# Graph attention over edge features, with residual add and layer normalisation

A Trainium2 kernel in raw Bass, and a series of changes to it. Each change is traced through the code, then its result is given.

The kernel projects the node features into a key/value table and a query table in DRAM, then walks the edges in chunks of 512, pipelined over five engines. For each chunk GpSimd gathers key/value rows into a ring of eight `kv` slots, and DMAs fill the `q_win`, `dst_b` and `ea` rings. ScalarE builds the one-hot `ohT` and the exponentials, TensorE forms edge projections, queries and per-window sums in PSUM, and VectorE multiplies, reduces and clamps the scores, transposes edges and adds the sums into `accT`. Counting semaphores such as `pe_step`, `score_ready`, `ea_turned`, `ohT_built`, `exp_done` and `msg_ready` order the engines, each compared with a chunk number. A further pass handles chunks whose destinations span more than one window, and a last loop adds the residual and normalises.

## The inputs

The reference program's inputs, by name, type and shape:

~~~text
x: float32 [12500, 96]
src: int32 [412500]
dst: int32 [412500]
edge_attr_96: float32 [412500, 96]
L0_gnn_Wq: float32 [96, 96]
L0_gnn_bq: float32 [96]
L0_gnn_Wk: float32 [96, 96]
L0_gnn_bk: float32 [96]
L0_gnn_We: float32 [96, 96]
L0_gnn_be: float32 [96]
L0_gnn_Wv: float32 [96, 96]
L0_gnn_bv: float32 [96]
~~~

## The kernel

This version passes the check below. Parts that the changes do not touch are left out, as marked.

~~~python
from contextlib import ExitStack
import concourse.bass as bass
from concourse import mybir
ALU = mybir.AluOpType
ACT = mybir.ActivationFunctionType
AX_X = mybir.AxisListType.X
F32 = mybir.dt.float32
BF16 = mybir.dt.bfloat16
I32 = mybir.dt.int32
I16 = mybir.dt.int16
P = 128
HEADS = 8
G = 4
CHUNK = P * G
WIN = 32
WIN_SHIFT = 5
PARTS = 3
SUM_LAG = 5
DEPTH = 4
MSG_RING = 8
OUT_RING = 8
TURN_DST = 9
SQ = 32
SEL = WIN * PARTS
SEL_READ = 106
SEL_LOAD = 102
RING = 8
HALF = RING // 2
EA_RING = 16
EA_GROUP = 8
EA_AHEAD = 12
IDX_RING = 16
IDX_GROUP = 4
IDX_AHEAD = 8
NP = 125
NP16 = 112
BATCH = 4
NOWHERE = -1.0e6
def at_least(engine, sem, value):
    if not (isinstance(value, int) and value <= 0):
        engine.wait_ge(sem, value)
def run_steps(engine, step, chunks, lag, round_values=None, lead=0, unroll=RING, ahead=0):
    rounds = (chunks - 1 - ahead) // unroll
    for s in range(-lead, unroll):
        step(s, s % unroll, None)
    with engine.Fori(1, rounds) as i:
        values = [None] * unroll if round_values is None else round_values(i)
        for u in range(unroll):
            step(i * unroll + u, u, values[u])
    for s in range(rounds * unroll, chunks + lag):
        step(s, s % unroll, None)
def run_batches(engine, step, batches, lag, shift=0, unroll=4):
    rounds = (batches - 1 - shift) // unroll
    for b in range(unroll + shift):
        step(b, b % unroll)
    with engine.Fori(1, rounds) as i:
        for u in range(unroll):
            step(i * unroll + u + shift, (u + shift) % unroll)
    for b in range(rounds * unroll + shift, batches + lag):
        step(b, b % unroll)
def gnn_kernel(nc, x, src, dst, edge_attr, Wq, bq, Wk, bk, We, be, Wv, bv, out):
    N, D = x.shape
    E = src.shape[0]
    HD = D // HEADS
    DA = D + 1
    DZ = D + HEADS
    C = (E + CHUNK - 1) // CHUNK
    FULL = E // CHUNK
    DUP = C * CHUNK - E
    NQ = 115
    NJ = FULL // NQ
    TILES = N // NP
    N_PAD = (N + WIN + P - 1) // P * P
    QSCALE = float(HD) ** -0.5
    EPS_LN = 1e-5
    assert NQ * NJ == FULL and FULL == C - 1 and NP * TILES == N
    BATCHES = TILES // BATCH
    assert TILES % BATCH == 0 and BATCHES % 4 == 1 and 1 << WIN_SHIFT == WIN
    assert N_PAD < 1 << 15 and SEL <= P
    assert G * D + WIN <= 512 and D % SQ == 0 and P % SQ == 0 and BATCH * max(DZ, NP) <= 512 and NQ * G <= 512 and BATCH % 2 == 0
    kv_dram = nc.dram_tensor("kv_table", (N, 2 * D), F32)
    q_dram = nc.dram_tensor("q_table", (N_PAD * PARTS, D), BF16)
    dst16_dram = nc.dram_tensor("dst_by_chunk", (C * CHUNK,), I16)
    base_dram = nc.dram_tensor("chunk_base", (C,), I32)
    extra_dram = nc.dram_tensor("chunk_extra_windows", (C,), I32)
    with ExitStack() as ctx:
        def sb(name, shape, dt=F32):
            return ctx.enter_context(nc.sbuf_tensor(name, shape, dt))
        def sem(name):
            return ctx.enter_context(nc.semaphore(name))
# ... lines 91 to 150 left out
        y_stats = sb("y_stats", [P, 2, BATCH, 6])
        mean_var = sb("mean_var", [P, 2, BATCH, 2])
        eps = sb("eps", [P, 1])
        std = sb("std", [P, 2, BATCH])
        std_inv = sb("std_inv", [P, 2, BATCH])
        shift = sb("shift", [P, 2, BATCH])
        bank = [ctx.enter_context(nc.psum_tensor(f"bank{i}", [P, 512], F32)) for i in range(8)]
        e_ps = [bank[i][:, 0:G * D] for i in range(DEPTH)]
        sum_ps = [bank[i][0:DZ, G * D:G * D + WIN] for i in range(DEPTH)]
        q_ps = bank[DEPTH:2 * DEPTH]
        iota_made = sem("iota_made")
        ident_step = sem("ident_step")
        ident_ready = sem("ident_ready")
        ones_ready = sem("ones_ready")
        zero_set = sem("zero_set")
        w_kvq_in = sem("w_kvq_in")
        w_e_in = sem("w_e_in")
        dst_in = sem("dst_in")
        src_in = sem("src_in")
# ... lines 170 to 196 left out
        node_id_ready = sem("node_id_ready")
        dst_turned = sem("dst_turned")
        rel_made = sem("rel_made")
        most_ready = sem("most_ready")
        acc_zeroed = sem("acc_zeroed")
        ea_in = [sem(f"ea_in{i}") for i in range(EA_RING // EA_GROUP)]
        dst_b_in = [sem(f"dst_b_in{i}") for i in range(2)]
        q_win_in = [sem(f"q_win_in{i}") for i in range(RING)]
        src_copied = sem("src_copied")
        loads_allowed = sem("loads_allowed")
        slots_taken = sem("slots_taken")
        kv_in = [sem(f"kv_in{i}") for i in range(RING)]
        pe_step = sem("pe_step")
        ea_turned = sem("ea_turned")
        away_done = sem("away_done")
        ohT_built = sem("ohT_built")
        kq_done = sem("kq_done")
        kqe_done = sem("kqe_done")
        heads_summed = sem("heads_summed")
# ... lines 216 to 260 left out
        NODE_PARTS = [(0, NP16), (NP16, NP)]
        def landed_half(engine, c, u):
            if isinstance(c, int):
                engine.wait_ge(dst_b_in[u // HALF], 16 * (c // RING + 1))
            else:
                engine.wait_ge(dst_b_in[u // HALF], (c - u) * (16 // RING) + 16)
        def landed(engine, sems, c, u, per_load):
            if isinstance(c, int):
                engine.wait_ge(sems[u], per_load * (c // RING + 1))
            else:
                engine.wait_ge(sems[u], (c - u) * (per_load // RING) + per_load)
        IN_TAB = "these tables hold a chunk's least destination and how many further windows it has"
        def load_bases(engine, first):
            return nc.values_load_multi_w_load_instructions(
                base_tab[0:1, bass.ds(first, RING)], engines=(engine.engine,), min_val=0, max_val=N - 1,
                skip_runtime_bounds_check_because=IN_TAB)[1]
        def taken(engine, sem, value=1):
            engine.wait_ge(sem, value)
            engine.sem_clear(sem)
        f_looked = sem("f_looked")
        def further_pass(engine, chunk, every=None):
            reach = engine.value_load(most[0:1, 0:1], min_val=0, max_val=N // WIN)
            with engine.If(reach > 0):
                with engine.Fori(0, C) as c:
                    if every is not None:
                        every(c)
                    extra = engine.value_load(extra_tab[0:1, bass.ds(c, 1)], min_val=0, max_val=N // WIN)
                    with engine.If(extra > 0):
                        chunk(c, extra)
                    engine.sem_inc(f_looked, 1)
        def wait_all(engine, sems):
            for u in range(4):
                engine.wait_ge(sems[u], 32 * ((BATCHES - u + 3) // 4))
        def wait_batch(engine, sems, b, u):
            ring = len(sems)
            engine.wait_ge(sems[u], 32 * (b // ring + 1) if isinstance(b, int) else (b - u) * (32 // ring) + 32)
        def within(node):
            return nc.s_assert_within(node, 0, N - 1, skip_runtime_bounds_check_because=
                                      "a chunk's windows end with the one that holds its greatest destination")
        def load_edges(engine, s, g):
            count = min(EA_GROUP, C - s) if isinstance(s, int) else EA_GROUP
            whole = count - 1 if isinstance(s, int) and s + count == C else count
            parts = [(s * CHUNK, g * EA_GROUP, whole)] + ([(E - CHUNK, g * EA_GROUP + whole, 1)] if whole < count else [])
            for edge, slot, chunks in parts:
                for k in range(0, D, SQ):
                    engine.dma_start(ea[k:k + SQ, slot:slot + chunks, :].rearrange("i c (b f) -> i (c b) f", f=SQ),
                                     edge_attr[bass.ds(edge, chunks * CHUNK), k:k + SQ].rearrange(
                                         "(b i) f -> i b f", i=SQ)).then_inc(ea_in[g], 16)
        def landed_edges(engine, c, u):
            if isinstance(c, int):
                last = c // EA_GROUP == (C - 1) // EA_GROUP
                engine.wait_ge(ea_in[u // EA_GROUP], 16 * (D // SQ) * (c // EA_RING + (2 if last else 1)))
            else:
                engine.wait_ge(ea_in[u // EA_GROUP], (c - u) * (16 * (D // SQ) // EA_RING) + 16 * (D // SQ))
        def load_destinations(engine, s, h):
            count = min(HALF, C - s) if isinstance(s, int) else HALF
            engine.dma_start(dst_b[:, h * HALF:h * HALF + count, :], dst16_dram[bass.ds(s * CHUNK, count * CHUNK)].rearrange(
                "(a c r) -> a c r", a=1, c=count).to_broadcast((SEL_LOAD, count, CHUNK))).then_inc(dst_b_in[h], 16)
        def load_x(engine, b, h):
            for lo, hi in NODE_PARTS:
                engine.dma_start(x_in[lo:hi, h, :, :], x_t[lo:hi, bass.ds(b * BATCH, BATCH), :]).then_inc(x_in_landed[h], 16)
        block = ctx.enter_context(nc.Block())
        @block.sync
        def _(sp):
            def node_batch(b, u):
                if not isinstance(b, int) or 4 <= b < BATCHES:
                    sp.wait_ge(x_turned, b - 3)
                    load_x(sp, b, u)
                if not isinstance(b, int) or b >= 3:
                    m, um = b - 3, (u - 3) % 4
                    sp.wait_ge(kv_evac, (m + 1) * 2)
                    for lo, hi in NODE_PARTS:
                        sp.dma_start(kv_t[lo:hi, bass.ds(m * BATCH, BATCH), :], kv_out[lo:hi, um, :, :]).then_inc(kv_stored[um], 16)
            for b in range(4):
                load_x(sp, b, b)
            sp.dma_start(w_e[0:D, :], We[:, :]).then_inc(w_e_in, 16)
            sp.dma_start(w_e[D:DA, :], be.rearrange("(a d) -> a d", a=1)).then_inc(w_e_in, 16)
            sp.wait_ge(pad_zeroed, 1)
            sp.dma_start(q_dram[N * PARTS:N_PAD * PARTS, :].rearrange("(n k) d -> n (k d)", k=PARTS), pad_rows[:, :]).then_inc(pad_stored, 16)
            run_batches(sp, node_batch, BATCHES, 3)
            def load_queries(u, base):
                sp.dma_start(q_win[:, u, :], q_dram[bass.ds(base * PARTS, SEL_READ), :]).then_inc(q_win_in[u], 16)
            def half_round(s, h, bases):
                sp.wait_ge(pe_step, s - HALF)
                sp.sem_inc(loads_allowed, 1)
                for k in range(min(HALF, C - s) if isinstance(s, int) else HALF):
                    base = sp.value_load(base_tab[0:1, bass.ds(s + k, 1)], min_val=0, max_val=N - 1) if bases is None else bases[k]
                    load_queries(h * HALF + k, base)
            sp.wait_ge(src_turned, NJ)
            sp.wait_ge(dst16_stored, 32)
            load_edges(sp, 0, 0)
            for h in range(2):
                load_destinations(sp, h * HALF, h)
            def store_queries(b, u):
                sp.wait_ge(q_parts_ready, b + 1)
                for lo, hi in NODE_PARTS:
                    sp.dma_start(q_t[lo:hi, bass.ds(b * BATCH, BATCH), :, :], q_out[lo:hi, u, :, :, :]).then_inc(q_stored[u], 16)
            run_batches(sp, store_queries, BATCHES, 0)
            sp.wait_ge(tabs_in, 48)
            sp.wait_ge(pad_stored, 16)
            wait_all(sp, q_stored)
            first_bases = load_bases(sp, 0)
            for u in range(RING):
                load_queries(u, first_bases[u])
            for g in range(1, EA_RING // EA_GROUP):
                load_edges(sp, g * EA_GROUP, g)
            rounds = (C - 1) // RING
            with sp.Fori(1, rounds) as i:
                bases = load_bases(sp, i * RING)
                for h in range(2):
                    half_round(i * RING + h * HALF, h, bases[h * HALF:(h + 1) * HALF])
            for s in range(rounds * RING, C, HALF):
                half_round(s, s // HALF % 2, None)
            sp.wait_ge(most_ready, 1)
            def first_edge_of(c):
                return nc.s_assert_within(c * CHUNK - (c // (C - 1)) * DUP, 0, E - CHUNK,
                                          skip_runtime_bounds_check_because="c is below C")
            def further(c, extra):
                base = sp.value_load(base_tab[0:1, bass.ds(c, 1)], min_val=0, max_val=N - 1)
                first_edge = first_edge_of(c)
                for k in range(0, D, SQ):
                    sp.dma_start(ea[k:k + SQ, 0, :].rearrange("i (b f) -> i b f", f=SQ),
                                 edge_attr[bass.ds(first_edge, CHUNK), k:k + SQ].rearrange("(b i) f -> i b f", i=SQ)).then_inc(f_ea_in, 16)
                sp.dma_start(dst_b[0:SEL, 0, :], dst16_dram[bass.ds(c * CHUNK, CHUNK)].rearrange(
                    "(a r) -> a r", a=1).to_broadcast((SEL, CHUNK))).then_inc(f_dst_in, 16)
                sp.dma_start(q_win[0:SEL, 0, :], q_dram[bass.ds(base * PARTS, SEL), :]).then_inc(f_q_win_in, 16)
                with sp.Fori(0, extra) as j:
                    taken(sp, f_load_go)
                    row = within(base + (j + 1) * WIN)
                    sp.dma_start(q_win[0:SEL, 0, :], q_dram[bass.ds(row * PARTS, SEL), :]).then_inc(f_q_win_in, 16)
                taken(sp, f_chunk_done)
            def load_res(b, u):
                for lo, hi in NODE_PARTS:
                    sp.dma_start(x_res[lo:hi, u, :, :], x_t[lo:hi, bass.ds(b * BATCH, BATCH), :]).then_inc(x_res_in[u], 16)
            sp.wait_ge(score_ready, 1)
            for b in range(4):
# ... lines 397 to 399 left out
            def output(b, u):
                if not isinstance(b, int) or 1 <= b and b + 3 < BATCHES:
                    sp.wait_ge(res_added, b)
                    load_res(b + 3, (u + 3) % 4)
                if not isinstance(b, int) or b >= 2:
                    v = (u - 2) % OUT_RING
                    sp.wait_ge(y_ready, b - 1)
                    for lo, hi in NODE_PARTS:
                        sp.dma_start(out_t[lo:hi, bass.ds((b - 2) * BATCH, BATCH), :], y[lo:hi, v, :, :]).then_inc(y_stored[v], 16)
            run_batches(sp, output, BATCHES, 2, 4, OUT_RING)
            for u in range(OUT_RING):
                sp.wait_ge(y_stored[u], 32 * ((BATCHES - u + OUT_RING - 1) // OUT_RING))
        @block.gpsimd
        def _(pool):
            nc.gpsimd.iota(iota_i[:, :], pattern=[[1, P]], base=0, channel_multiplier=0).then_inc(iota_made, 1)
            nc.gpsimd.iota(part_i[:, :], pattern=[[0, 1]], base=0, channel_multiplier=1).then_inc(iota_made, 1)
            pool.wait_ge(iota_made, 2)
            nc.gpsimd.iota(sel_row_i[:, :], pattern=[[0, 1]], base=0,
                           channel_multiplier=(512 + PARTS - 1) // PARTS).then_inc(iota_made, 1)
            pool.wait_ge(iota_made, 3)
            nc.gpsimd.memset(xT[D:DA, 0:4 * BATCH * NP], 1.0).then_inc(ones_ready, 1)
            for lo, hi in ((0, NP16), (NP16, NQ)):
                pool.dma_start(dst_nat[lo:hi, :].bitcast(I32), dst[lo * NJ * CHUNK:hi * NJ * CHUNK].rearrange(
                    "(q r) -> q r", q=hi - lo)).then_inc(dst_in, 16)
            pool.dma_start(dst_end_row, dst[E - CHUNK:E].rearrange("(a r) -> a r", a=1)).then_inc(ends_in, 16)
            pool.dma_start(dst_end[:, :], dst[E - CHUNK:E].rearrange("(g p) -> p g", g=G), allow_slow_non_contiguous=True).then_inc(ends_in, 16)
            for lo, hi in ((0, NP16), (NP16, NQ)):
                pool.dma_start(src_nat[lo:hi, :].bitcast(I32), src[lo * NJ * CHUNK:hi * NJ * CHUNK].rearrange(
                    "(q r) -> q r", q=hi - lo)).then_inc(src_in, 16)
            pool.dma_start(src_end[:, :], src[E - CHUNK:E].rearrange("(g p) -> p g", g=G), allow_slow_non_contiguous=True).then_inc(src_end_in, 16)
            pool.wait_ge(ones_ready, 1)
            nc.gpsimd.memset(pad_rows[:, :], 0.0).then_inc(pad_zeroed, 1)
# ... lines 432 to 445 left out
            pool.wait_ge(dst16_made, 2)
            pool.dma_start(dst16_dram[0:FULL * CHUNK].rearrange("(q r) -> q r", q=NQ), dst16).then_inc(dst16_stored, 16)
            pool.dma_start(dst16_dram[FULL * CHUNK:C * CHUNK].rearrange("(a r) -> a r", a=1), dst16_end).then_inc(dst16_stored, 16)
            pool.wait_ge(src_in, 32)
            nc.gpsimd.tensor_copy(src_nat, src_nat.bitcast(I32)).then_inc(src_float, 1)
            pool.wait_ge(range_ready, 1)
            pool.dma_start(base_dram[0:FULL].rearrange("(q j) -> q j", j=NJ), lohi_i[0:NQ, 0, :]).then_inc(range_stored, 16)
            pool.dma_start(extra_dram[0:FULL].rearrange("(q j) -> q j", j=NJ), lohi_i[0:NQ, 3, :]).then_inc(range_stored, 16)
            pool.dma_start(base_dram[FULL:C].rearrange("(a r) -> a r", a=1), lohi_end_i[:, 0:1]).then_inc(range_stored, 16)
            pool.dma_start(extra_dram[FULL:C].rearrange("(a r) -> a r", a=1), lohi_end_i[:, 3:4]).then_inc(range_stored, 16)
            pool.wait_ge(range_stored, 64)
            pool.dma_start(base_tab[:, :], base_dram.rearrange("(a c) -> a c", a=1)).then_inc(tabs_in, 16)
            pool.dma_start(extra_tab[:, :], extra_dram.rearrange("(a c) -> a c", a=1)).then_inc(tabs_in, 16)
            pool.dma_start(base_all[:, :], base_dram.rearrange("(a c) -> a c", a=1).to_broadcast((P, C))).then_inc(tabs_in, 16)
            wait_all(pool, kv_stored)
            def step(s, u, _):
                slot = u % RING
                at_least(pool, msg_ready, s - RING + 1)
                if u % IDX_GROUP == 0:
                    pool.wait_ge(src_copied, s + IDX_GROUP if not isinstance(s, int) else min(s + IDX_GROUP, C))
                pool.sem_inc(slots_taken, 1)
                for g in range(G):
                    pool.indirect_dma_start(kv[:, slot, g, :], None, kv_dram[:, :],
                                            bass.IndirectOffsetOnAxis(ap=src_idx[:, u, g:g + 1], axis=0)
                                            ).then_inc(kv_in[slot], 16)
            run_steps(pool, step, C, 0, unroll=IDX_RING)
            def gather(c):
                taken(pool, f_src_in)
                for g in range(G):
                    pool.indirect_dma_start(kv[:, 0, g, :], None, kv_dram[:, :],
                                            bass.IndirectOffsetOnAxis(ap=src_idx[:, 0, g:g + 1], axis=0)
                                            ).then_inc(f_kv_in, 16)
            def further(c, extra):
                pool.sem_inc(f_looked, 1)
            pool.wait_ge(most_ready, 1)
            further_pass(pool, further, gather)
            def finish(b, u):
                if not isinstance(b, int) or b < BATCHES:
                    pool.wait_ge(y_attended, b + 1)
                    wait_batch(pool, x_res_in, b, u % 4)
                    nc.gpsimd.tensor_tensor(y[0:NP, u, :, :], y[0:NP, u, :, :], x_res[0:NP, u % 4, :, :], ALU.add).then_inc(res_added, 1)
                if not isinstance(b, int) or b >= 2:
                    w = u % 2
# ... lines 489 to 491 left out
                    pool.wait_ge(mean_negated, b - 1)
                    nc.gpsimd.tensor_tensor(shift[0:NP, w, :], shift[0:NP, w, :], std_inv[0:NP, w, :], ALU.mult).then_inc(coef_ready, 1)
            run_batches(pool, finish, BATCHES, 2, 0, OUT_RING)
        @block.tensor
# ... lines 496 to 521 left out
            def turn(j, nat, ps, turned):
                for g in range(G):
                    last = nc.tensor.transpose(ps[:, g * NQ:(g + 1) * NQ],
                                               nat[:, j * CHUNK + g * P:j * CHUNK + (g + 1) * P], ident[0:NQ, 0:NQ])
                last.then_inc(turned, 1)
# ... lines 527 to 537 left out
            def query_batch(b, u):
                at_least(pe, q_first_off, b - 3)
                for j in range(BATCH):
                    last = nc.tensor.matmul(bank[2 + u][0:NP, j * D:(j + 1) * D], xT[:, (b * BATCH + j) * NP:(b * BATCH + j + 1) * NP],
                                            w_kvq[:, 2 * D:3 * D], start=True, stop=True)
                last.then_inc(q_done, 1)
# ... lines 544 to 552 left out
            def step(s, u, _):
                n, v, w = s - SUM_LAG, u % DEPTH, (u - SUM_LAG) % MSG_RING
                projecting = not isinstance(s, int) or s < C
                summing = not isinstance(s, int) or n >= 0
                if projecting:
                    pe.wait_ge(ea_turned, s + 1)
                    for g in range(G):
                        if g == 1:
                            pe.wait_ge(ohT_built, s + 1)
                        nc.tensor.matmul(e_ps[v][:, g * D:(g + 1) * D], eaT[:, v, g * P:(g + 1) * P],
                                         w_e[:, :], start=True, stop=True)
                    landed(pe, q_win_in, s, u, 16)
                    for g in range(G):
                        last = nc.tensor.matmul(q_ps[v][:, g * D:(g + 1) * D], ohT[:, u, g * P:(g + 1) * P], q_win[0:SEL, u, :],
                                                start=(g == 0), stop=(g == G - 1), skip_group_check=True)
                else:
                    pe.wait_ge(msg_ready, n + 1)
                if summing:
                    for g in range(G):
                        last = nc.tensor.matmul(sum_ps[v], msg[:, w, g, :], oh[:, w % DEPTH, g, :],
                                                start=(g == 0), stop=(g == G - 1), skip_group_check=True)
                last.then_inc(pe_step, 1)
            run_steps(pe, step, C, SUM_LAG)
            def further(c, extra):
                def add_queries(first):
                    taken(pe, f_ohT_built)
                    taken(pe, f_q_win_in, 16)
                    for g in range(G):
                        last = nc.tensor.matmul(q_ps[0][:, g * D:(g + 1) * D], away[:, 0, g * P:(g + 1) * P], q_win[0:SEL, 0, :],
                                                start=first and g == 0, stop=(g == G - 1), skip_group_check=True)
                    last.then_inc(f_q_added, 1)
                taken(pe, f_turned)
                for g in range(G):
                    last = nc.tensor.matmul(e_ps[0][:, g * D:(g + 1) * D], eaT[:, 0, g * P:(g + 1) * P], w_e[:, :],
                                            start=True, stop=True)
                last.then_inc(f_e_ready, 1)
                add_queries(True)
                with pe.Fori(0, extra) as j:
                    add_queries(False)
                taken(pe, f_msg_ready)
                with pe.Fori(0, extra) as j:
                    taken(pe, f_oh_built)
                    for g in range(G):
                        last = nc.tensor.matmul(sum_ps[1], msg[:, 0, g, :], oh[:, 0, g, :],
                                                start=(g == 0), stop=(g == G - 1))
                    last.then_inc(f_sums_ready, 1)
                    taken(pe, f_acc_added)
                pe.sem_inc(f_chunk_done, 1)
                pe.sem_inc(f_chunk_done_act, 1)
# ... lines 602 to 605 left out
            def turn_back(b, u):
                h = u % 2
                at_least(pe, y_attended, b - 1)
                for j in range(BATCH):
                    last = nc.tensor.transpose(bank[h][0:NP, j * DZ:(j + 1) * DZ], acc_cols[:, b * BATCH + j, :], ident[0:DZ, 0:DZ])
                last.then_inc(acc_turned, 1)
# ... lines 612 to 614 left out
        def _(act):
            for k, (w, b) in enumerate(((Wk, bk), (Wv, bv), (Wq, bq))):
                act.dma_start(w_kvq[0:D, k * D:(k + 1) * D], w[:, :]).then_inc(w_kvq_in, 16)
                act.dma_start(w_kvq[D:DA, k * D:(k + 1) * D],
                              b.rearrange("(a d) -> a d", a=1)).then_inc(w_kvq_in, 16)
            def node_batch(b, u):
                h = u % 2
                if not isinstance(b, int) or b < BATCHES:
                    act.wait_ge(x_turned, b + 1)
                    nc.scalar.copy(xT[0:D, bass.ds(b * (BATCH * NP), BATCH * NP)], bank[h][0:D, 0:BATCH * NP]).then_inc(x_copied, 1)
                if not isinstance(b, int) or b >= 1:
                    m, um = b - 1, (u - 1) % 4
                    if not isinstance(b, int) or m >= 4:
                        wait_batch(act, kv_stored, m - 4, um)
                    for k in range(2):
                        act.wait_ge(kv_done, m * 2 + k + 1)
                        nc.scalar.copy(kv_out[0:NP, um, 2 * k:2 * k + 2, :],
                                       bank[2 + 2 * (1 - h) + k][0:NP, 0:4 * D].rearrange("p (j d) -> p j d", d=2 * D)).then_inc(kv_evac, 1)
            run_batches(act, node_batch, BATCHES, 1, 1)
            def copy_sources(s, u):
                count = max(0, min(IDX_GROUP, C - s)) if isinstance(s, int) else IDX_GROUP
                if count > 0:
                    nc.scalar.copy(src_idx[:, u:u + count, :], src_tab[:, bass.ds(s * G, count * G)].rearrange(
                        "p (c g) -> p c g", g=G)).then_inc(src_copied, count)
            act.wait_ge(src_made, NJ + 1)
            for s in range(0, IDX_AHEAD, IDX_GROUP):
                copy_sources(s, s)
            def query_batch(b, u):
                if not isinstance(b, int) or b < BATCHES:
                    act.wait_ge(q_done, b + 1)
                    if not isinstance(b, int) or b >= 4:
                        wait_batch(act, q_stored, b - 4, u)
                    nc.scalar.copy(q_out[0:NP, u, :, 0, :], bank[2 + u][0:NP, 0:BATCH * D].rearrange(
                        "p (j d) -> p j d", d=D)).then_inc(q_first, 1)
                    if u % 2 == 1:
                        nc.scalar.copy(accT[:, bass.ds(b * (BATCH * NP), BATCH * NP)],
                                       zero[:, 0:1].to_broadcast((P, BATCH * NP))).then_inc(acc_zeroed, 1)
                if not isinstance(b, int) or b >= 1:
                    act.wait_ge(q_first_off, b)
                    nc.scalar.copy(q_out[0:NP, (u - 1) % 4, :, 1, :], q_rest[0:NP, (u - 1) % 2, :, :]).then_inc(q_second, 1)
            act.wait_ge(zero_set, 1)
            run_batches(act, query_batch, BATCHES, 1, 1)
            act.wait_ge(node_id_ready, 1)
            def step(s, u, _):
                m, t, w = s - 1, s + DEPTH, (u + DEPTH) % RING
                if not isinstance(s, int) or 0 <= m < C:
                    act.wait_ge(score_ready, m + 1)
                    nc.scalar.activation(msg[:, (u - 1) % MSG_RING, :, D:DZ],
                                         score[:, (u - 1) % 2, :].rearrange("p (g h) -> p g h", g=G), ACT.Exp).then_inc(exp_done, 1)
                if not isinstance(s, int) or t < C:
                    if w % HALF == 0:
                        landed_half(act, t, w)
                    nc.scalar.activation(away[:, u % 2, :], dst_b[0:SEL, w, :], ACT.Abs,
                                         bias=minus_id[:, bass.ds(t, 1)]).then_inc(away_done, 1)
                    act.wait_ge(away_done, t + 1)
                    nc.scalar.activation(ohT[:, w, :], away[:, u % 2, :], ACT.Relu, bias=1.0, scale=-1.0).then_inc(ohT_built, 1)
                    if w % HALF == HALF - 1 and (not isinstance(t, int) or t + HALF + 1 < C):
                        load_destinations(act, t + HALF + 1, w // HALF)
                if u % IDX_GROUP == 0 and (not isinstance(s, int) or s >= 0):
                    copy_sources(s + IDX_AHEAD, (u + IDX_AHEAD) % IDX_RING)
                if u % EA_GROUP == EA_AHEAD % EA_GROUP and (not isinstance(s, int) or 0 <= s and s + EA_AHEAD < C):
                    load_edges(act, s + EA_AHEAD, (u + EA_AHEAD) % EA_RING // EA_GROUP)
            run_steps(act, step, C, 1, lead=DEPTH, unroll=IDX_RING, ahead=EA_AHEAD + EA_GROUP)
            def further(c, extra):
                taken(act, f_score_ready)
                nc.scalar.activation(msg[:, 0, :, D:DZ], score[:, 0, :].rearrange("p (g h) -> p g h", g=G),
                                     ACT.Exp).then_inc(f_exp_done, 1)
                taken(act, f_chunk_done_act)
            def sources(c):
                nc.scalar.copy(src_idx[:, 0, :], src_tab[:, bass.ds(c * G, G)]).then_inc(f_src_in, 1)
                act.wait_ge(f_kv_in, (c + 1) * (16 * G))
            act.wait_ge(most_ready, 1)
            further_pass(act, further, sources)
            act.wait_ge(eps_set, 1)
            def output(b, u):
                if not isinstance(b, int) or 1 <= b <= BATCHES:
                    h = (u - 1) % 2
                    act.wait_ge(var_ready, b)
                    nc.scalar.activation(std[0:NP, h, :], mean_var[0:NP, h, :, 1], ACT.Sqrt, bias=eps[0:NP, 0:1]).then_inc(rooted, 1)
                if not isinstance(b, int) or b >= 2:
                    v = (u - 2) % OUT_RING
                    act.wait_ge(coef_ready, b - 1)
                    for j in range(BATCH):
                        last = nc.scalar.activation(y[0:NP, v, j, :], y[0:NP, v, j, :], ACT.Identity,
# ... lines 699 to 702 left out
        def _(dve):
# ... lines 704 to 707 left out
            nc.vector.tensor_copy(part[:, :], part_i[:, :]).then_inc(ident_step, 1)
            nc.vector.tensor_scalar(sel_row_i[:, :], sel_row_i[:, :], 9, None, ALU.logical_shift_right).then_inc(ident_step, 1)
            dve.wait_ge(ident_step, 3)
            nc.vector.tensor_copy(sel_row[:, :], sel_row_i[:, :]).then_inc(ident_step, 1)
            nc.vector.tensor_tensor(ident[:, :], iota[:, :], part[:, 0:1].to_broadcast((P, P)), ALU.is_equal).then_inc(ident_ready, 1)
            dve.wait_ge(w_kvq_in, 16 * 6)
            nc.vector.tensor_scalar(w_kvq[:, 2 * D:3 * D], w_kvq[:, 2 * D:3 * D], QSCALE, None, ALU.mult).then_inc(w_q_scaled, 1)
            rows = dst_nat.rearrange("q (j r) -> q j r", j=NJ)
            dve.wait_ge(dst_float, 1)
            nc.vector.tensor_reduce(lohi[0:NQ, 0, :], rows, AX_X, ALU.min).then_inc(range_step, 1)
            nc.vector.tensor_reduce(lohi[0:NQ, 1, :], rows, AX_X, ALU.max).then_inc(range_step, 1)
            dve.wait_ge(ends_in, 32)
            nc.vector.tensor_reduce(lohi_end[:, 0:1], dst_end_row, AX_X, ALU.min).then_inc(range_step, 1)
            nc.vector.tensor_reduce(lohi_end[:, 1:2], dst_end_row, AX_X, ALU.max).then_inc(range_step, 1)
            dve.wait_ge(range_step, 4)
# ... lines 723 to 771 left out
            def step(s, u, base):
                a, m, n, t = s, s - 1, s - SUM_LAG, s + DEPTH
                ua, um, v = u % RING, (u - 1) % RING, u % DEPTH
                scores = not isinstance(s, int) or 0 <= a < C
                messages = not isinstance(s, int) or 0 <= m < C
                sums = not isinstance(s, int) or n >= 0
                if not isinstance(s, int) or s >= 0:
                    dve.wait_ge(pe_step, a + 1)
                if messages:
                    nc.vector.tensor_tensor(oh[:, um % DEPTH, :, :], iota[:, 0:WIN].unsqueeze(1).to_broadcast((P, G, WIN)),
                                            rel[:, bass.ds(m * G, G)].unsqueeze(2).to_broadcast((P, G, WIN)),
                                            ALU.is_equal)
                if not isinstance(s, int) or 1 <= a <= C:
                    dve.wait_ge(score_ready, a)
                elif a > C:
                    dve.wait_ge(acc_added, n)
                if sums:
                    if base is None:
                        base = dve.value_load(base_tab[0:1, bass.ds(n, 1)], min_val=0, max_val=N - 1)
                    acc = accT[0:DZ, bass.ds(base, WIN)]
                    nc.vector.tensor_tensor(acc, sum_ps[v], acc, ALU.add).then_inc(acc_added, 1)
                if scores:
                    landed(dve, kv_in, a, ua, 16 * G)
                    nc.vector.tensor_tensor(kqe[:, :, :], kv[:, ua, :, 0:D],
                                            q_ps[v][:, 0:G * D].rearrange("p (g d) -> p g d", g=G), ALU.mult).then_inc(kq_done, 1)
                    dve.wait_ge(kq_done, a + 1)
                    nc.vector.tensor_tensor(kqe[:, :, :], kqe[:, :, :],
                                            e_ps[v].rearrange("p (g d) -> p g d", g=G), ALU.mult).then_inc(kqe_done, 1)
                if messages:
                    dve.wait_ge(exp_done, m + 1)
                    nc.vector.tensor_tensor(msg[:, um % MSG_RING, :, 0:D].rearrange("p g (h d) -> p g h d", d=HD),
                                            kv[:, um, :, D:2 * D].rearrange("p g (h d) -> p g h d", d=HD),
                                            msg[:, um % MSG_RING, :, D:DZ].unsqueeze(3).to_broadcast((P, G, HEADS, HD)),
                                            ALU.mult).then_inc(msg_ready, 1)
                if scores:
                    dve.wait_ge(kqe_done, a + 1)
                    nc.vector.tensor_reduce(raw_score[:, :], kqe[:, :, :].rearrange("p g (h d) -> p (g h) d", d=HD),
                                            AX_X, ALU.add).then_inc(heads_summed, 1)
                if not isinstance(s, int) or t < C:
                    w = (u + DEPTH) % EA_RING
                    if w % EA_GROUP == 0:
                        landed_edges(dve, t, w)
                    nc.vector.transpose(eaT[0:D, v, :], ea[:, w, :]).then_inc(ea_turned, 1)
                if scores:
                    dve.wait_ge(heads_summed, a + 1)
                    nc.vector.tensor_scalar(score[:, ua % 2, :], raw_score[:, :], -5.0, 5.0, ALU.max, ALU.min).then_inc(score_ready, 1)
            run_steps(dve, step, C, SUM_LAG, lambda i: [base for k in range(2) for base in load_bases(dve, i * EA_RING + k * RING - SUM_LAG)],
                      lead=DEPTH, unroll=EA_RING, ahead=DEPTH + EA_GROUP)
            def further(c, extra):
                base = dve.value_load(base_tab[0:1, bass.ds(c, 1)], min_val=0, max_val=N - 1)
                def find_queries():
                    taken(dve, f_id_set)
                    nc.vector.tensor_tensor(f_ohT, dst_b[0:SEL, 0, :], f_node_id[:, 0:1].to_broadcast((SEL, CHUNK)),
                                            ALU.is_equal).then_inc(f_ohT_built, 1)
                    taken(dve, f_q_added)
                nc.vector.tensor_scalar(f_node_id[:, :], minus_id[:, bass.ds(c, 1)], -1.0, None, ALU.mult).then_inc(f_id_set, 1)
                taken(dve, f_ea_in, 16 * (D // SQ))
                nc.vector.transpose(eaT[0:D, 0, :], ea[:, 0, :]).then_inc(f_turned, 1)
                taken(dve, f_dst_in, 16)
                find_queries()
                with dve.Fori(0, extra) as j:
                    dve.sem_inc(f_load_go, 1)
                    nc.vector.tensor_scalar(f_node_id[:, :], f_node_id[:, :], float(WIN), None, ALU.add).then_inc(f_id_set, 1)
                    find_queries()
                dve.wait_ge(f_kv_in, (c + 1) * (16 * G))
                nc.vector.tensor_tensor(kqe[:, :, :], kv[:, 0, :, 0:D],
                                        q_ps[0][:, 0:G * D].rearrange("p (g d) -> p g d", g=G), ALU.mult).then_inc(f_kq_done, 1)
                taken(dve, f_kq_done)
                taken(dve, f_e_ready)
                nc.vector.tensor_tensor(kqe[:, :, :], kqe[:, :, :],
                                        e_ps[0].rearrange("p (g d) -> p g d", g=G), ALU.mult).then_inc(f_kqe_done, 1)
                taken(dve, f_kqe_done)
                nc.vector.tensor_reduce(raw_score[:, :], kqe[:, :, :].rearrange("p g (h d) -> p (g h) d", d=HD),
                                        AX_X, ALU.add).then_inc(f_heads_summed, 1)
                taken(dve, f_heads_summed)
                nc.vector.tensor_scalar(score[:, 0, :], raw_score[:, :], -5.0, 5.0, ALU.max, ALU.min).then_inc(f_score_ready, 1)
                taken(dve, f_exp_done)
                nc.vector.tensor_tensor(msg[:, 0, :, 0:D].rearrange("p g (h d) -> p g h d", d=HD),
                                        kv[:, 0, :, D:2 * D].rearrange("p g (h d) -> p g h d", d=HD),
                                        msg[:, 0, :, D:DZ].unsqueeze(3).to_broadcast((P, G, HEADS, HD)),
                                        ALU.mult).then_inc(f_msg_ready, 1)
                nc.vector.tensor_copy(f_rel[:, :], rel[:, bass.ds(c * G, G)]).then_inc(f_rel_set, 1)
                taken(dve, f_rel_set)
                with dve.Fori(0, extra) as j:
                    nc.vector.tensor_scalar(f_rel[:, :], f_rel[:, :], float(-WIN), None, ALU.add).then_inc(f_rel_set, 1)
                    taken(dve, f_rel_set)
                    nc.vector.tensor_tensor(f_oh, iota[:, 0:WIN].unsqueeze(1).to_broadcast((P, G, WIN)),
                                            f_rel[:, :].unsqueeze(2).to_broadcast((P, G, WIN)),
                                            ALU.is_equal).then_inc(f_oh_built, 1)
                    taken(dve, f_sums_ready)
                    acc = accT[0:DZ, bass.ds(within(base + (j + 1) * WIN), WIN)]
                    nc.vector.tensor_tensor(acc, sum_ps[1], acc, ALU.add).then_inc(f_acc_added, 1)
# ... lines 864 to 903 left out
_INS = ['x', 'src', 'dst', 'edge_attr_96', 'L0_gnn_Wq', 'L0_gnn_bq', 'L0_gnn_Wk', 'L0_gnn_bk',
        'L0_gnn_We', 'L0_gnn_be', 'L0_gnn_Wv', 'L0_gnn_bv']
def kernel(**inputs):
# ... lines 907 to 912 left out
    for name in _INS:
        a = _np.ascontiguousarray(inputs[name])
        arrays[f"in_{name}_dram"] = a
        args.append(nc.dram_tensor(f"in_{name}_dram", a.shape, _mybir.dt.from_np(a.dtype), kind="ExternalInput").ap())
    args.append(nc.dram_tensor("out_0_dram", inputs["x"].shape, _mybir.dt.float32, kind="ExternalOutput").ap())
# ... lines 918 to 921 left out
~~~

## The check

Each version is built for the chip and then run in the instruction-level simulator with its race detector on. The run must end, and the outputs must be finite and agree with the reference within bounds. A version can fail by a data race (a PSUM bank conflict among them), a semaphore race, a deadlock, NaN or inf, wrong values, a read of memory that it has not written, or a refusal by the build. The simulator fills memory that was never written with NaN and refuses most reads of bytes that still belong to an earlier tile.

## Change 1, to the kernel above

~~~diff
--- before.py
+++ after.py
@@ -27,11 +27,12 @@
 RING = 8
 HALF = RING // 2
 EA_RING = 16
-EA_GROUP = 8
-EA_AHEAD = 12
+EA_GROUP = 4
+EA_AHEAD = 16
 IDX_RING = 16
 IDX_GROUP = 4
 IDX_AHEAD = 8
+FREE_ROUNDS = 4
 NP = 125
 NP16 = 112
 BATCH = 4
@@ -203,7 +204,6 @@
         dst_b_in = [sem(f"dst_b_in{i}") for i in range(2)]
         q_win_in = [sem(f"q_win_in{i}") for i in range(RING)]
         src_copied = sem("src_copied")
-        loads_allowed = sem("loads_allowed")
         slots_taken = sem("slots_taken")
         kv_in = [sem(f"kv_in{i}") for i in range(RING)]
         pe_step = sem("pe_step")
@@ -316,6 +316,8 @@
             count = min(HALF, C - s) if isinstance(s, int) else HALF
             engine.dma_start(dst_b[:, h * HALF:h * HALF + count, :], dst16_dram[bass.ds(s * CHUNK, count * CHUNK)].rearrange(
                 "(a c r) -> a c r", a=1, c=count).to_broadcast((SEL_LOAD, count, CHUNK))).then_inc(dst_b_in[h], 16)
+        def load_queries(engine, u, base):
+            engine.dma_start(q_win[:, u, :], q_dram[bass.ds(base * PARTS, SEL_READ), :]).then_inc(q_win_in[u], 16)
         def load_x(engine, b, h):
             for lo, hi in NODE_PARTS:
                 engine.dma_start(x_in[lo:hi, h, :, :], x_t[lo:hi, bass.ds(b * BATCH, BATCH), :]).then_inc(x_in_landed[h], 16)
@@ -338,14 +340,6 @@
             sp.wait_ge(pad_zeroed, 1)
             sp.dma_start(q_dram[N * PARTS:N_PAD * PARTS, :].rearrange("(n k) d -> n (k d)", k=PARTS), pad_rows[:, :]).then_inc(pad_stored, 16)
             run_batches(sp, node_batch, BATCHES, 3)
-            def load_queries(u, base):
-                sp.dma_start(q_win[:, u, :], q_dram[bass.ds(base * PARTS, SEL_READ), :]).then_inc(q_win_in[u], 16)
-            def half_round(s, h, bases):
-                sp.wait_ge(pe_step, s - HALF)
-                sp.sem_inc(loads_allowed, 1)
-                for k in range(min(HALF, C - s) if isinstance(s, int) else HALF):
-                    base = sp.value_load(base_tab[0:1, bass.ds(s + k, 1)], min_val=0, max_val=N - 1) if bases is None else bases[k]
-                    load_queries(h * HALF + k, base)
             sp.wait_ge(src_turned, NJ)
             sp.wait_ge(dst16_stored, 32)
             load_edges(sp, 0, 0)
@@ -361,16 +355,9 @@
             wait_all(sp, q_stored)
             first_bases = load_bases(sp, 0)
             for u in range(RING):
-                load_queries(u, first_bases[u])
+                load_queries(sp, u, first_bases[u])
             for g in range(1, EA_RING // EA_GROUP):
                 load_edges(sp, g * EA_GROUP, g)
-            rounds = (C - 1) // RING
-            with sp.Fori(1, rounds) as i:
-                bases = load_bases(sp, i * RING)
-                for h in range(2):
-                    half_round(i * RING + h * HALF, h, bases[h * HALF:(h + 1) * HALF])
-            for s in range(rounds * RING, C, HALF):
-                half_round(s, s // HALF % 2, None)
             sp.wait_ge(most_ready, 1)
             def first_edge_of(c):
                 return nc.s_assert_within(c * CHUNK - (c // (C - 1)) * DUP, 0, E - CHUNK,
@@ -458,9 +445,12 @@
             pool.dma_start(extra_tab[:, :], extra_dram.rearrange("(a c) -> a c", a=1)).then_inc(tabs_in, 16)
             pool.dma_start(base_all[:, :], base_dram.rearrange("(a c) -> a c", a=1).to_broadcast((P, C))).then_inc(tabs_in, 16)
             wait_all(pool, kv_stored)
-            def step(s, u, _):
+            def step(s, u, paced):
                 slot = u % RING
-                at_least(pool, msg_ready, s - RING + 1)
+                if paced:
+                    pool.wait_ge(pe_step, s + 1)
+                else:
+                    at_least(pool, msg_ready, s - RING + 1)
                 if u % IDX_GROUP == 0:
                     pool.wait_ge(src_copied, s + IDX_GROUP if not isinstance(s, int) else min(s + IDX_GROUP, C))
                 pool.sem_inc(slots_taken, 1)
@@ -655,8 +645,8 @@
             act.wait_ge(zero_set, 1)
             run_batches(act, query_batch, BATCHES, 1, 1)
             act.wait_ge(node_id_ready, 1)
-            def step(s, u, _):
-                m, t, w = s - 1, s + DEPTH, (u + DEPTH) % RING
+            def step(s, u, base):
+                m, t, w, r = s - 1, s + DEPTH, (u + DEPTH) % RING, s + RING - 1
                 if not isinstance(s, int) or 0 <= m < C:
                     act.wait_ge(score_ready, m + 1)
                     nc.scalar.activation(msg[:, (u - 1) % MSG_RING, :, D:DZ],
@@ -666,6 +656,10 @@
                         landed_half(act, t, w)
                     nc.scalar.activation(away[:, u % 2, :], dst_b[0:SEL, w, :], ACT.Abs,
                                          bias=minus_id[:, bass.ds(t, 1)]).then_inc(away_done, 1)
+                    if not isinstance(s, int) or m >= 0 and r < C:
+                        if base is None:
+                            base = act.value_load(base_tab[0:1, bass.ds(r, 1)], min_val=0, max_val=N - 1)
+                        load_queries(act, (u - 1) % RING, base)
                     act.wait_ge(away_done, t + 1)
                     nc.scalar.activation(ohT[:, w, :], away[:, u % 2, :], ACT.Relu, bias=1.0, scale=-1.0).then_inc(ohT_built, 1)
                     if w % HALF == HALF - 1 and (not isinstance(t, int) or t + HALF + 1 < C):
@@ -673,8 +667,11 @@
                 if u % IDX_GROUP == 0 and (not isinstance(s, int) or s >= 0):
                     copy_sources(s + IDX_AHEAD, (u + IDX_AHEAD) % IDX_RING)
                 if u % EA_GROUP == EA_AHEAD % EA_GROUP and (not isinstance(s, int) or 0 <= s and s + EA_AHEAD < C):
+                    if isinstance(s, int) and s == 0:
+                        act.wait_ge(ea_turned, EA_GROUP)
                     load_edges(act, s + EA_AHEAD, (u + EA_AHEAD) % EA_RING // EA_GROUP)
-            run_steps(act, step, C, 1, lead=DEPTH, unroll=IDX_RING, ahead=EA_AHEAD + EA_GROUP)
+            run_steps(act, step, C, 1, lambda i: [base for k in range(2) for base in load_bases(act, i * EA_RING + (k + 1) * RING - 1)],
+                      lead=DEPTH, unroll=IDX_RING, ahead=EA_AHEAD + EA_GROUP)
             def further(c, extra):
                 taken(act, f_score_ready)
                 nc.scalar.activation(msg[:, 0, :, D:DZ], score[:, 0, :].rearrange("p (g h) -> p g h", g=G),
~~~

The change moves the q_win refills after the first RING from half_round on the sync queue to one load per step on the scalar queue, loads edges in groups of four, sixteen chunks ahead, and gives the gather step an unused pacing branch. Two things are to be checked: whether each q_win slot is overwritten only after its matmuls have read it, and whether each ea group is reloaded only after its transposes.

At scalar step s, `load_queries(act, (u - 1) % RING, base)` puts chunk r = s + 7 into slot (s - 1) % 8, replacing chunk m = s - 1. Earlier in that step stands `act.wait_ge(score_ready, m + 1)`. Vector step m raises that count after `dve.wait_ge(pe_step, a + 1)`, and `pe_step` m + 1 sits on tensor step m's last matmul. The Trainium skill's TensorE page has matmuls complete in program order, so the query reads are done. SP supplies chunks 0 to 7, steps from 1 supply 8 onward, and the loop's bases start at i * 16 + 7, which is r.

At u % 4 == 0, scalar step s loads chunks s + 16 to s + 19 over chunks s to s + 3. Vector step s - 1 transposes chunk s + 3 and then clamps, raising `score_ready` to s; VectorE's queue is FIFO, and scalar step s waits for that value. Step 0 has m = -1 and no such wait, and there `act.wait_ge(ea_turned, EA_GROUP)` requires four transposes, chunks 0 to 3. The gather receives None as `paced` and keeps its `msg_ready` wait.

Verdict: it passes the check.

Result: the version passed the check.

## Change 2, on top of change 1

~~~diff
--- before.py
+++ after.py
@@ -78,7 +78,7 @@
     BATCHES = TILES // BATCH
     assert TILES % BATCH == 0 and BATCHES % 4 == 1 and 1 << WIN_SHIFT == WIN
     assert N_PAD < 1 << 15 and SEL <= P
-    assert G * D + WIN <= 512 and D % SQ == 0 and P % SQ == 0 and BATCH * max(DZ, NP) <= 512 and NQ * G <= 512 and BATCH % 2 == 0
+    assert G * D + WIN + G * HEADS <= 512 and D % SQ == 0 and P % SQ == 0 and BATCH * max(DZ, NP) <= 512 and NQ * G <= 512 and BATCH % 2 == 0
     kv_dram = nc.dram_tensor("kv_table", (N, 2 * D), F32)
     q_dram = nc.dram_tensor("q_table", (N_PAD * PARTS, D), BF16)
     dst16_dram = nc.dram_tensor("dst_by_chunk", (C * CHUNK,), I16)
@@ -158,6 +158,7 @@
         bank = [ctx.enter_context(nc.psum_tensor(f"bank{i}", [P, 512], F32)) for i in range(8)]
         e_ps = [bank[i][:, 0:G * D] for i in range(DEPTH)]
         sum_ps = [bank[i][0:DZ, G * D:G * D + WIN] for i in range(DEPTH)]
+        weight_ps = [bank[i][:, G * D + WIN:G * D + WIN + G * HEADS] for i in range(DEPTH)]
         q_ps = bank[DEPTH:2 * DEPTH]
         iota_made = sem("iota_made")
         ident_step = sem("ident_step")
@@ -458,7 +459,15 @@
                     pool.indirect_dma_start(kv[:, slot, g, :], None, kv_dram[:, :],
                                             bass.IndirectOffsetOnAxis(ap=src_idx[:, u, g:g + 1], axis=0)
                                             ).then_inc(kv_in[slot], 16)
-            run_steps(pool, step, C, 0, unroll=IDX_RING)
+            rounds = C // IDX_RING
+            for s in range(IDX_RING):
+                step(s, s, False)
+            for lo, hi, paced in ((1, FREE_ROUNDS, False), (FREE_ROUNDS, rounds, True)):
+                with pool.Fori(lo, hi) as i:
+                    for u in range(IDX_RING):
+                        step(i * IDX_RING + u, u, paced)
+            for s in range(rounds * IDX_RING, C):
+                step(s, s % IDX_RING, True)
             def gather(c):
                 taken(pool, f_src_in)
                 for g in range(G):
@@ -649,8 +658,9 @@
                 m, t, w, r = s - 1, s + DEPTH, (u + DEPTH) % RING, s + RING - 1
                 if not isinstance(s, int) or 0 <= m < C:
                     act.wait_ge(score_ready, m + 1)
+                    nc.scalar.activation(weight_ps[(u - 1) % DEPTH], score[:, (u - 1) % 2, :], ACT.Exp).then_inc(exp_done, 1)
                     nc.scalar.activation(msg[:, (u - 1) % MSG_RING, :, D:DZ],
-                                         score[:, (u - 1) % 2, :].rearrange("p (g h) -> p g h", g=G), ACT.Exp).then_inc(exp_done, 1)
+                                         score[:, (u - 1) % 2, :].rearrange("p (g h) -> p g h", g=G), ACT.Exp)
                 if not isinstance(s, int) or t < C:
                     if w % HALF == 0:
                         landed_half(act, t, w)
@@ -798,8 +808,8 @@
                     dve.wait_ge(exp_done, m + 1)
                     nc.vector.tensor_tensor(msg[:, um % MSG_RING, :, 0:D].rearrange("p g (h d) -> p g h d", d=HD),
                                             kv[:, um, :, D:2 * D].rearrange("p g (h d) -> p g h d", d=HD),
-                                            msg[:, um % MSG_RING, :, D:DZ].unsqueeze(3).to_broadcast((P, G, HEADS, HD)),
-                                            ALU.mult).then_inc(msg_ready, 1)
+                                            weight_ps[um % DEPTH].rearrange("p (g h) -> p g h", g=G).unsqueeze(3).to_broadcast(
+                                                (P, G, HEADS, HD)), ALU.mult).then_inc(msg_ready, 1)
                 if scores:
                     dve.wait_ge(kqe_done, a + 1)
                     nc.vector.tensor_reduce(raw_score[:, :], kqe[:, :, :].rearrange("p g (h d) -> p (g h) d", d=HD),
~~~

The change writes the exponentials to a new weight_ps region of PSUM as well as to msg, raises exp_done on the PSUM write, multiplies from weight_ps, and paces later gathers by pe_step. Two things are to be checked: whether the scalar write of msg columns D:DZ is ordered before the sum matmuls read them, and whether weight_ps accesses stay clear of matmul writes to the same bank.

In the scalar step the `weight_ps` activation carries `.then_inc(exp_done, 1)`; the `msg` activation behind it carries nothing. Tensor step n + 5 sums chunk n. While projecting, it first waits for `ohT_built` n + 6, raised in scalar step n + 1 after both writes on a FIFO queue. From s = C only `pe.wait_ge(msg_ready, n + 1)` remains, and that follows `exp_done`, not the `msg` write. The last five sums are therefore unordered, a fault at the end of the loop.

With D = 96, as the input name `edge_attr_96` says, `e_ps[0]` is columns 0 to 383 of bank 0 and `weight_ps[0]` columns 416 to 447. Scalar step 1 writes the latter after `score_ready` >= 1; vector step 0 raises that, and its only wait on TensorE is for `pe_step` >= 1.

Before its clamp, vector step 0 transposes chunk 4, bringing `ea_turned` to 5, and scalar step 0 has brought `ohT_built` to 5. Tensor step 4 may then write `e_ps[0]` while ScalarE writes bank 0, with no semaphore between them. The Trainium skill's PSUM page makes this a collision even on disjoint columns. It arises at chunk 0, long before the tail.

Verdict: it fails with a data race.

Result: the version failed with a data race.

~~~text
PsumBankConflict: PSUM bank conflict (core 0): Activation WRITE(bank0) and the earlier PE WRITE(bank0) both use PSUM bank 0, partitions 0-31, and nothing orders them: the earlier instruction is PE instruction #392 and engine Activation is only synchronized with PE instructions through #364. Two engines may not access one 2048-byte PSUM bank within the same 32-partition quadrant at the same time, reads included and whether or not their bytes overlap (here partitions 0-127 on PE and 0-127 on Activation): the bank is one single-ported RAM per partition and the hardware does not arbitrate. On trn2 the NEFF runs to completion and NRT reports TRAINIUM_NC_ERROR_TYPE_PSUM_COLLISION (NRT_EXEC_COMPLETED_WITH_ERR, code 1004), a colliding read can return corrupted data and a colliding Activation or DVE write is mostly dropped; measured for every pairing of a PE write, an Activation read or write and a DVE read or write in one block, clean across quadrants and across banks. Order the two with a semaphore wait, or put them on different banks. (neuron-cc's scheduler fences such pairs, in a pass concourse does not run; Tile serializes the accesses to each PSUM bank.)
[cut]
~~~

## Change 3, on top of change 1

~~~diff
--- before.py
+++ after.py
@@ -458,7 +458,15 @@
                     pool.indirect_dma_start(kv[:, slot, g, :], None, kv_dram[:, :],
                                             bass.IndirectOffsetOnAxis(ap=src_idx[:, u, g:g + 1], axis=0)
                                             ).then_inc(kv_in[slot], 16)
-            run_steps(pool, step, C, 0, unroll=IDX_RING)
+            rounds = C // IDX_RING
+            for s in range(IDX_RING):
+                step(s, s, False)
+            for lo, hi, paced in ((1, FREE_ROUNDS, False), (FREE_ROUNDS, rounds, True)):
+                with pool.Fori(lo, hi) as i:
+                    for u in range(IDX_RING):
+                        step(i * IDX_RING + u, u, paced)
+            for s in range(rounds * IDX_RING, C):
+                step(s, s % IDX_RING, True)
             def gather(c):
                 taken(pool, f_src_in)
                 for g in range(G):
@@ -656,10 +664,6 @@
                         landed_half(act, t, w)
                     nc.scalar.activation(away[:, u % 2, :], dst_b[0:SEL, w, :], ACT.Abs,
                                          bias=minus_id[:, bass.ds(t, 1)]).then_inc(away_done, 1)
-                    if not isinstance(s, int) or m >= 0 and r < C:
-                        if base is None:
-                            base = act.value_load(base_tab[0:1, bass.ds(r, 1)], min_val=0, max_val=N - 1)
-                        load_queries(act, (u - 1) % RING, base)
                     act.wait_ge(away_done, t + 1)
                     nc.scalar.activation(ohT[:, w, :], away[:, u % 2, :], ACT.Relu, bias=1.0, scale=-1.0).then_inc(ohT_built, 1)
                     if w % HALF == HALF - 1 and (not isinstance(t, int) or t + HALF + 1 < C):
@@ -667,11 +671,8 @@
                 if u % IDX_GROUP == 0 and (not isinstance(s, int) or s >= 0):
                     copy_sources(s + IDX_AHEAD, (u + IDX_AHEAD) % IDX_RING)
                 if u % EA_GROUP == EA_AHEAD % EA_GROUP and (not isinstance(s, int) or 0 <= s and s + EA_AHEAD < C):
-                    if isinstance(s, int) and s == 0:
-                        act.wait_ge(ea_turned, EA_GROUP)
                     load_edges(act, s + EA_AHEAD, (u + EA_AHEAD) % EA_RING // EA_GROUP)
-            run_steps(act, step, C, 1, lambda i: [base for k in range(2) for base in load_bases(act, i * EA_RING + (k + 1) * RING - 1)],
-                      lead=DEPTH, unroll=IDX_RING, ahead=EA_AHEAD + EA_GROUP)
+            run_steps(act, step, C, 1, lead=DEPTH, unroll=IDX_RING, ahead=EA_AHEAD + EA_GROUP)
             def further(c, extra):
                 taken(act, f_score_ready)
                 nc.scalar.activation(msg[:, 0, :, D:DZ], score[:, 0, :].rearrange("p (g h) -> p g h", g=G),
~~~

The change splits the gather loop into free and pe_step-paced rounds, and removes from the scalar step the load_queries call, its base values and the ea_turned wait before the first edge load. Two things are to be checked: whether q_win and q_win_in are still supplied for every chunk from RING on, and whether ea slots 0 to 3 are transposed before load_edges at step 0 overwrites them.

SP's loop `load_queries(sp, u, first_bases[u])` gives each of the eight `q_win_in` semaphores 16. Tensor step 8 reads slot 0 again and `landed` asks for 8 * 2 + 16 = 32. The deleted scalar call was the refill for chunk 8 onward in the version this starts from, so slot 0 stays at 16 and tensor step 8 cannot pass. Before `landed`, that step waits for `ohT_built` >= 9, which scalar step 4 raises, so an event in scalar step 0 comes earlier.

In scalar step 0, u % 4 == 0 holds and `load_edges(act, s + EA_AHEAD, ...)` writes chunks 16 to 19 into `ea` slots 0 to 3. Those slots hold chunks 0 to 3, read by `nc.vector.transpose(eaT[0:D, v, :], ea[:, w, :])` in vector steps -4 to -1, whose only increment is `ea_turned`.

Scalar steps -4 to 0 wait for `dst_b_in` and their own `away_done`; m is negative, so `score_ready` is first awaited in step 1. With the `ea_turned` wait deleted, nothing holds the DMA behind even chunk 0's transpose, and the write races with that read.

Verdict: it fails with a data race.

Result: the version failed with a data race.

~~~text
RaceCondition: Single-core race (core 0)
WRITE(ea_mem) without proper synchronization with prior op READ(ea_mem) which is DVE instruction #103, but this WRITE is only synchronized with DVE instructions through #99. The current op is SDMA packets on HWDGE queue of Activation (qActDynamicHW) engines 0,1,2,3,4,5,6,7,8,9,10,11,12,13,14,15 (#7 on engine 0).
Prior Instruction I-4094 : DVE StreamTranspose wait:S[ea_in0]>=48 out=[dt.float32@eaT_set:[[2048, 96], [1, 512]]] in=[dt.float32@ea_mem_set:[[8192, 96], [1, 512]]]  update:S[ea_turned]++1
[cut]
~~~
